# A change to a kernel

A Trainium2 kernel in raw Bass. Each change is traced through the code before it is run; then its result is given, and at the end why.

## The kernel

This version passes the check below. Parts that the changes do not touch are left out, as marked.

~~~python
from contextlib import ExitStack
import concourse.bass as bass
from concourse import mybir
ALU = mybir.AluOpType
ACT = mybir.ActivationFunctionType
F32 = mybir.dt.float32
BF16 = mybir.dt.bfloat16
I32 = mybir.dt.int32
AX_X = mybir.AxisListType.X
P = 128
SRC_BITS = 14
LO_BITS = 7
BIG = float(2.0 ** 100)
# ... lines 14 to 17 left out
def center(v, link, agg, bias, squares, col, blocks):
    _, _, width = agg.shape
    link(v.tensor_tensor(agg, agg, bias[:, :].unsqueeze(1).broadcast_to([P, blocks, width]), ALU.add))
# ... lines 21 to 57 left out
def adj_ffn_kernel(nc, x, adj, item_feat, W_item, b_item, W_user, b_user, W_gat, att_src, att_dst, b_gat,
                   ln_gamma, ln_beta, W1, b1, W2, b2, edge_index, out):
    N, D = x.shape
# ... lines 61 to 74 left out
    LOADS = [5] * 6 + [4] * 12
    assert sum(LOADS) == KT
    LOFF = [sum(LOADS[:c]) for c in range(len(LOADS))]
    NLD = len(LOADS)
    LW = max(LOADS) * 32
    CHUNKS = LOADS
    assert sum(CHUNKS) == KT
    COFF = [sum(CHUNKS[:c]) for c in range(len(CHUNKS))]
    NCH = len(CHUNKS)
    PER = NCH // NLD
# ... lines 85 to 87 left out
    assert NLD % NRAW == 0 and NCH % NT == 0
    EC = E // P
    HC = EC // 2
    VH = 736
    VC = 2 * VH
    UC = 480
    NBLK = NB * BATCH // P
# ... lines 95 to 99 left out
    NTRI = BATCH // P * TPB // TRI
    ROWS_AS = NTRI * PARTS * HEADS
    TINY = float(2.0 ** -126)
    OUT_OF_LIST = 131072
    EMPTY = 200 << SRC_BITS
    HIST_FROM = 11
    HIST_N = 22
# ... lines 107 to 117 stand in the diff
    lanes_dram = nc.dram_tensor("edge_lanes", [NBLK, CAP], BF16).ap()
    with ExitStack() as ctx:
        def sb(name, shape, dt=F32):
            return ctx.enter_context(nc.sbuf_tensor(name, shape, dt))
        def pb(name, shape, dt=F32):
            return ctx.enter_context(nc.psum_tensor(name, shape, dt))
        ident = sb("ident", [P, P])
        identb = sb("identb", [P, P], BF16)
        ones = sb("ones", [P, P])
        iota_lane = sb("iota_lane", [P, P], BF16)
        lane_col = sb("lane_col", [P, 1])
        iota_blk = sb("iota_blk", [P, NBLK])
# ... lines 130 to 132 left out
        left_count = sb("left_count", [P, 1], I32)
        source = sb("source", [P, NBLK * TPB], I32)
# ... lines 135 to 137 left out
        slot = hsb("slot", [P, UC], I32)
        pay = hsb("pay", [P, UC], I32)
# ... lines 140 to 147 left out
        def psem(name):
            return prep.enter_context(nc.semaphore(name))
        edge_x = psb("edge_x", [P, HC], I32)
        edge_y = psb("edge_y", [P, HC], I32)
        bufA = psb("bufA", [P, HC], I32)
        bufB = psb("bufB", [P, HC], I32)
        bufC = psb("bufC", [P, HC], I32)
        valid = psb("valid", [P, VC], I32)
        codeB = psb("codeB", [P, VC], I32)
# ... lines 157 to 168 left out
        both = psb("both", [P, PAIRS])
        hist_ps = prep.enter_context(nc.psum_tensor("hist_ps", [NBLK, P], F32))
        base_ps = prep.enter_context(nc.psum_tensor("base_ps", [P, NBLK], F32))
        s_ld = psem("edges_loaded")
        s_free = psem("edge_buffers_free")
        s_ldy = psem("second_destinations_loaded")
        s_ldx = psem("second_sources_loaded")
        s_const = psem("constants_ready")
        s_prep = psem("prep_step")
        s_hot = psem("onehots_ready")
        s_side = psem("lane_sides_ready")
        s_cum = psem("running_counts_read")
        s_step = psem("counts_parted")
# ... lines 182 to 192 stand in the diff
            def step(ins, width=0):
                n[0] += 1
                ins.then_inc(s_prep, 1)
                yield 0.1 + width / 960.0
                dve.wait_ge(s_prep, n[0])
            def compact(key, shift, length, spare, marks, kept):
                for bit in compact_stages(length):
# ... lines 200 to 204 left out
                    if not last:
                        yield from step(v.scalar_tensor_tensor(out=spare[:, nxt:length], in0=marks[:, nxt:length],
                                                               scalar=0.0, in1=shift[:, nxt:length],
                                                               op0=ALU.is_equal, op1=ALU.mult), length - nxt)
                        if length - bit > nxt:
                            yield from step(v.copy_predicated(spare[:, nxt:length - bit], marks[:, nxt + bit:length],
                                                              shift[:, nxt + bit:length]), length - nxt - bit)
                    yield from step(v.copy_predicated(key[:, 0:m], marks[:, bit:bit + m], key[:, bit:bit + m]), m)
                    spare, shift = shift, spare
            invalid, holes = bufA[:, :].bitcast(F32), bufB[:, :].bitcast(F32)
            for h, (code, src) in enumerate(((edge_x, edge_y), (edge_y, edge_x))):
# ... lines 216 to 219 left out
                yield from step(v.tensor_scalar(invalid, code[:, :], float(N), None, ALU.is_ge), HC / 2)
                yield from step(v.tensor_tensor_scan(holes, invalid, invalid, 0.0, ALU.add, ALU.max), HC)
                yield from step(v.scalar_tensor_tensor(out=bufC[:, :], in0=invalid, scalar=0.0, in1=holes,
                                                       op0=ALU.is_equal, op1=ALU.mult), HC)
                yield from step(v.tensor_scalar(nval[:, h:h + 1], holes[:, HC - 1:HC], -1.0, float(HC),
                                                ALU.mult, ALU.add))
                yield from step(v.tensor_scalar(code[:, :], code[:, :], SRC_BITS, None, ALU.logical_shift_left), HC / 2)
                if h == 1:
                    dve.wait_ge(s_ldx, 16)
                yield from step(v.tensor_scalar(src[:, :], src[:, :], float(N - 1), None, ALU.min), HC / 2)
                yield from step(v.tensor_tensor(code[:, :], code[:, :], src[:, :], ALU.bitwise_or), HC)
                if h == 0:
                    v.nop().then_inc(s_free, 1)
                yield from compact(code[:, :], bufC[:, :], HC, bufB[:, :], bufA[:, :], VH)
                yield from step(v.tensor_copy(valid[:, h * VH:(h + 1) * VH], code[:, 0:VH]), VH / 2)
                if h == 0:
                    v.nop().then_inc(s_free, 1)
            dve.wait_ge(s_const, 1)
            dst_i, work, live_i, clamped_i, loose_i = (t[:, 0:VC] for t in (bufA, bufB, bufC, edge_x, edge_y))
# ... lines 239 to 243 left out
            yield from step(v.scalar_tensor_tensor(out=clamped, in0=work, scalar=float(N - 1), in1=live,
                                                   op0=ALU.is_ge, op1=ALU.mult), VC)
            yield from step(v.scalar_tensor_tensor(out=loose, in0=work, scalar=float(N - 1), in1=live,
                                                   op0=ALU.is_lt, op1=ALU.mult), VC)
            yield from step(v.tensor_scalar(dst_i, valid[:, :], SRC_BITS, None, ALU.logical_shift_right), VC / 2)
            yield from step(v.tensor_scalar(dst_i, dst_i, float(N), None, ALU.min), VC / 2)
# ... lines 250 to 253 left out
            yield from step(v.scalar_tensor_tensor(out=blk_edge[:, :], in0=clamped, scalar=float(P), in1=work,
                                                   op0=ALU.mult, op1=ALU.add), VC)
            yield from step(v.memset(side_lane[:, 0, 0, :], 0.0))
            yield from step(v.memset(hot_blk[:, 0, 0, :], 0.0))
            v.nop().then_inc(s_z, 1)
            fixed, holes2, shift2, marks2 = dst_i.bitcast(F32), work.bitcast(F32), live_i, clamped_i
            yield from step(v.tensor_scalar(fixed, loose, 0.0, None, ALU.is_equal), VC / 2)
            yield from step(v.tensor_tensor_scan(holes2, fixed, fixed, 0.0, ALU.add, ALU.max), VC)
            yield from step(v.tensor_tensor(shift2, loose, holes2, ALU.mult), VC)
            yield from step(v.tensor_scalar(nval[:, 2:3], holes2[:, VC - 1:VC], -1.0, float(VC), ALU.mult, ALU.add))
            yield from compact(codeB[:, :], shift2, VC, dst_i, marks2, UC)
# ... lines 265 to 271 stand in the diff
            yield from step(v.tensor_scalar(c[6], short, SRC_BITS + LO_BITS, None, ALU.logical_shift_right), UC / 2)
            yield from step(v.tensor_scalar(c[6], c[6], float(NBLK - 1), None, ALU.min), UC / 2)
            yield from step(v.tensor_scalar(live2, iota_col[:, 0:UC], nval[:, 2:3], None, ALU.is_lt), UC / 2)
# ... lines 275 to 289 stand in the diff
            yield from step(v.tensor_scalar(second, second, float(SHARE), None, ALU.mult))
            v.nop().then_inc(s_tot, 1)
            yield "bases"
            dve.wait_ge(s_base, 1)
            yield from step(v.tensor_scalar(base[:, :], base_ps[:, :], float(MOST), None, ALU.min))
# ... lines 295 to 304 stand in the diff
            yield from step(v.scalar_tensor_tensor(out=rank, in0=rank, scalar=float(SHARE), in1=same,
                                                   op0=ALU.mult, op1=ALU.subtract), UC)
            yield from step(v.tensor_tensor(rank, rank, keep, ALU.mult), UC)
            yield from step(v.tensor_tensor(rank, rank, same, ALU.add), UC)
            yield from step(v.scalar_tensor_tensor(out=keep, in0=rank, scalar=float(CAP), in1=live2,
                                                   op0=ALU.is_le, op1=ALU.mult), UC)
            yield from step(v.tensor_tensor_scan(count, live2, keep, 0.0, ALU.add, ALU.subtract), UC)
            yield from step(v.scalar_tensor_tensor(out=same, in0=blk_of, scalar=float(CAP), in1=rank,
                                                   op0=ALU.mult, op1=ALU.add), UC)
            yield from step(v.tensor_scalar(same, same, float(-(P * CAP + 1 + OUT_OF_LIST)), None, ALU.add), UC / 2)
            yield from step(v.tensor_tensor(same, same, keep, ALU.mult), UC)
            yield from step(v.tensor_scalar(slot[:, :], same, float(OUT_OF_LIST), None, ALU.add), UC / 2)
            v.nop().then_inc(s_slot, 1)
            yield from step(v.tensor_scalar(nval[:, 0:2], nval[:, 0:2], float(-VH), 0.0, ALU.add, ALU.max))
            yield from step(v.tensor_scalar(nval[:, 2:3], nval[:, 2:3], float(-UC), 0.0, ALU.add, ALU.max))
# ... lines 320 to 332 stand in the diff
        with setup:
            def ssb(name, shape, dt=F32):
                return setup.enter_context(nc.sbuf_tensor(name, shape, dt))
            def sem(name):
                return setup.enter_context(nc.semaphore(name))
            items = ssb("items", [P, KT, D])
            items_rest = ssb("items_rest", [RES, D])
            items_t = ssb("items_t", [P, 2, 4, P])
# ... lines 341 to 347 left out
            empties = ssb("empties", [P, NBLK * TPB], I32)
# ... lines 349 to 363 left out
            def _(sp):
                sp.dma_start(edge_x[:, :], e_halves[1, 0]).then_inc(s_ld, 16)
                sp.dma_start(edge_y[:, :], e_halves[0, 0]).then_inc(s_ld, 16)
# ... lines 367 to 382 left out
            def _(pool):
# ... lines 384 to 386 left out
                nc.gpsimd.iota(iota_blk[:, :], [[1, NBLK]], base=P, channel_multiplier=0,
# ... lines 388 to 394 left out
                nc.gpsimd.memset(ones[:, :], 1.0).then_inc(s_pool, 1)
# ... lines 396 to 401 left out
                nc.gpsimd.affine_select(out=tri[:, :], in_=ones[:, :], compare_op=ALU.is_gt, fill=0.0, base=0,
                                        pattern=[[1, P]], channel_multiplier=-1).then_inc(s_pool, 1)
                pool.wait_ge(s_pool, 12)
                pool.nop().then_inc(s_const, 1)
# ... lines 406 to 414 left out
                pool.dma_start(edge_y[:, :], e_halves[1, 1]).then_inc(s_ldy, 16)
# ... lines 416 to 480 left out
            def _(dve):
                n = [0]
                v = nc.vector
                def link(ins):
                    n[0] += 1
                    ins.then_inc(s_dve, 1)
# ... lines 487 to 492 left out
                run_prep(prep_chain, 40.0)
# ... lines 494 to 497 left out
        with one:
            def osb(name, shape, dt=F32):
                return one.enter_context(nc.sbuf_tensor(name, shape, dt))
            def sem(name):
                return one.enter_context(nc.semaphore(name))
# ... lines 503 to 514 left out
            y = osb("y", [P, 4, D])
            yT = osb("yT", [P, BATCH])
            rows = osb("rows", [P, 2, 4, ROW])
            ignored = osb("ignored", [P, 2, 4, D], BF16)
            eps_col = osb("eps_col", [P, 1])
            total = osb("total", [P, 2, 4])
            minus = osb("minus", [P, 2, 4])
            spread = osb("spread", [P, 2, 4])
# ... lines 523 to 530 stand in the diff
            y_ps = one.enter_context(nc.psum_tensor("y_ps", [P, 4, P], F32))
            row_ps = one.enter_context(nc.psum_tensor("row_ps", [P, 4, ROW], F32))
            s_raw = [sem(f"adj_loaded{k}") for k in range(NRAW)]
            s_turn = sem("adj_turned")
            s_mm = sem("chunk_multiplied")
            s_rawr = sem("rest_loaded")
            s_turnr = sem("rest_turned")
            s_mmr = sem("rest_multiplied")
# ... lines 539 to 548 left out
            s_relu = sem("relu_done")
            s_rt = sem("r_turned")
            s_x1 = sem("x1_ready")
            s_y = sem("y_ready")
            s_yt = sem("y_turned")
            s_ytc = sem("yT_copied")
            s_row = sem("rows_projected")
            s_rowc = sem("rows_copied")
# ... lines 557 to 562 stand in the diff
            s_lists = sem("lists_loaded")
            s_rows2 = sem("lane_rows_ready")
            s_lanes = sem("lane_rows_stored")
            s_past = sem("waits_passed")
            def wait(eng, s, value):
                if not isinstance(value, int) or value > 0:
                    eng.wait_ge(s, value)
            def wait_alone(eng, s, value):
                wait(eng, s, value)
                if not isinstance(value, int):
                    eng.nop().then_inc(s_past, 1)
            def batches(eng, body, tail=None):
                for i in range(3):
                    body(i, i % 2)
                with eng.Fori(0, (NB - 4) // 2) as k:
# ... lines 578 to 580 left out
                if tail is not None:
# ... lines 582 to 604 left out
            def _(pool):
# ... lines 606 to 608 left out
                for j in range(UC):
# ... lines 610 to 612 left out
                pool.wait_ge(s_scat, 16 * UC)
# ... lines 614 to 620 left out
            def _(sp):
                def body(i, par):
                    last = isinstance(i, int) and i == NB - 1
                    n_rows = LAST_ROWS if last else BATCH
                    u0 = i * BATCH
                    def rows_of(t, n, i):
                        at = i * BATCH
                        return t[at:at + n, :] if isinstance(at, int) else t[bass.ds(at, n), :]
                    if isinstance(i, int) and i == 0:
                        sp.wait_ge(s_zero, 1)
                    wait_alone(sp, s_x1, i - 1)
                    whole_x, over_x = divmod(n_rows, P)
                    sp.dma_start(xt[:, par, 0:whole_x, :],
                                 rows_of(x, whole_x * P, i).rearrange("(t p) f -> p t f", p=P)).then_inc(s_x[par], 16)
                    if over_x:
                        sp.dma_start(xt[0:over_x, par, whole_x, :], x[u0 + whole_x * P:u0 + n_rows, :]
                                     ).then_inc(s_x[par], 16)
                    wait_alone(sp, s_turnr, i)
                    load_rows(sp, i, raw_rest[:, :, 0:RES], slice(KT * P, NI), s_rawr)
                    for c in range(NLD):
                        load_span(sp, i, c, (0, 1))
                batches(sp, body)
            @block.tensor
            def _(pe):
# ... lines 645 to 672 left out
                def body(i, par, hist=None):
                    first = isinstance(i, int) and i == 0
                    cols = LAST_COLS if isinstance(i, int) and i == NB - 1 else BATCH
                    wait(pe, s_relu, i - 1)
                    pe.wait_ge(s_turnr, i + 1)
                    nc.tensor.matmul(acc[par][:, 0:cols], h_rest[:, :], turned_rest[0:RES, 0:cols // 32, :], start=True, stop=False,
                                     skip_group_check=True).then_inc(s_mmr, 1)
                    for c, nb in enumerate(CHUNKS):
                        pe.wait_ge(s_turn, i * NCH + c + 1)
                        t = turned[:, c % NT, 0:GR * 32 * nb].rearrange("p (g b r) -> p g b r", g=GR, b=nb)
                        for b in range(nb):
                            mm = nc.tensor.matmul(acc[par][:, 0:cols], h_items[:, COFF[c] + b, :], t[:, 0:cols // 32, b, :],
                                                  start=False, stop=False, skip_group_check=True)
                        mm.then_inc(s_mm, 1)
                        if hist is not None:
                            histogram(*hist, c)
                        if c == 2 and not first:
                            turn_r(i)
                        if c == 5:
                            pe.wait_ge(s_u, i + 1)
                            wait(pe, s_utc, i)
                            for k in range(4):
                                mm = nc.tensor.transpose(u_ps[:, k, :], u[:, k, :], ident[:, :])
                            mm.then_inc(s_ut, 1)
                        if c == 12 and not first:
                            turn_y(i)
                        if c == 14 and not first:
                            project(i)
                    pe.wait_ge(s_utc, i + 1)
                    nc.tensor.matmul(acc[par][:, 0:cols], w_userT[:, :], uT[:, 0:cols], start=False, stop=True,
                                     skip_group_check=True).then_inc(s_wu, 1)
# ... lines 704 to 709 left out
                with pe.Fori(0, (BASE_AFTER - 2) // 2) as k:
# ... lines 711 to 714 left out
                with pe.Fori(0, (HIST_FROM - 1 - BASE_AFTER) // 2) as k:
                    body(k * 2 + BASE_AFTER + 1, 1)
                    body(k * 2 + BASE_AFTER + 2, 0)
# ... lines 718 to 720 left out
                for i in range(HIST_FROM, NB):
                    body(i, i % 2, ((i - HIST_FROM) * HIST_N, HIST_N if i < NB - 1 else HIST_LAST))
                pe.wait_ge(s_left, 1)
                nc.tensor.matmul(base_ps[:, 0:1], ones[:, :], nval[:, 4:5], start=True, stop=True).then_inc(s_leftp, 1)
# ... lines 725 to 728 left out
            def _(act):
                def relu(i, par):
                    act.wait_ge(s_wu, i)
                    wait(act, s_rt, i - 1)
                    nc.scalar.activation(rT[:, :], acc[par][:, :], ACT.Relu, bias=bias_user[:, 0:1]).then_inc(s_relu, 1)
                def deviate(src, which, value):
                    for k in range(4):
                        ins = nc.scalar.activation(ignored[:, 0, k, :], src[:, k, :], ACT.Identity,
                                                   accum_out=total[:, which, k:k + 1])
                    ins.then_inc(s_sum, 1)
                    wait_alone(act, s_sum, value)
                    nc.scalar.activation(minus[:, which, :], total[:, which, :], ACT.Copy, scale=-1.0 / D
                                         ).then_inc(s_mean, 1)
                    wait_alone(act, s_mean, value)
                    for k in range(4):
                        ins = nc.scalar.activation(ignored[:, 1, k, :], src[:, k, :], ACT.Square,
                                                   bias=minus[:, which, k:k + 1],
                                                   accum_out=spread[:, which, k:k + 1])
                    ins.then_inc(s_sq, 1)
                    wait_alone(act, s_sq, value)
                    nc.scalar.activation(dev[:, which, :], spread[:, which, :], ACT.Sqrt, bias=eps_col[:, :],
                                         scale=1.0 / D).then_inc(s_dev, 1)
                def normalize(dst, src, which, value):
                    act.wait_ge(s_inv, value)
                    for k in range(4):
                        ins = nc.scalar.activation(dst[:, k, :], src[:, k, :], ACT.Identity,
                                                   bias=shift[:, which, k:k + 1], scale=rdev[:, which, k:k + 1])
                    return ins
# ... lines 757 to 774 left out
                def sides(i, c):
                    if c < 0:
                        i, c = i - 1, c + NCH
                    if not isinstance(i, int) or i < HIST_FROM:
                        return
                    g0, n = (i - HIST_FROM) * HIST_N, HIST_N if i < NB - 1 else HIST_LAST
                    for g in range(g0 + c * n // NCH, g0 + (c + 1) * n // NCH):
                        act.wait_ge(s_hist, max(g - NSIDE, -1) + 3)
                        for j in range(HG):
# ... lines 784 to 791 stand in the diff
                    if first:
                        act.wait_ge(s_zero, 1)
                    for c in range(0, 3):
                        load(i, c)
                    act.wait_ge(s_x[par], half(i, par) * 16 + 16 + (16 if isinstance(i, int) and i == NB - 1 else 0))
                    deviate(xt[:, par, :, :], 0, 1 if first else i * 2)
                    for c in range(3, 5):
                        load(i, c)
                    if not first:
                        relu(i, 1 - par)
                    load(i, 5)
                    normalize(u, xt[:, par, :, :], 0, 1 if first else i * 2).then_inc(s_u, 1)
                    for c in range(6, 9):
                        load(i, c)
                    act.wait_ge(s_ut, i + 1)
                    wait(act, s_wu, i)
                    nc.scalar.activation(uT[:, :], u_ps[:, :, :], ACT.Copy).then_inc(s_utc, 1)
                    load(i, 9)
                    if not first:
                        act.wait_ge(s_x1, i)
                        deviate(x1[:, 1 - par, :, :], 1, i * 2 + 1)
                    for c in range(10, 13):
                        load(i, c)
                    if not first:
                        normalize(y, x1[:, 1 - par, :, :], 1, i * 2 + 1).then_inc(s_y, 1)
                        act.dma_start(dram_rows(x1_dram, i), x1[:, 1 - par, :, :]).then_inc(s_x1st[1 - par], 16)
                    for c in range(13, 16):
                        load(i, c)
                    if not first:
                        turn_out(i)
                    for c in range(16, 18):
                        load(i, c)
                    if not first:
                        rows_out(i, 1 - par)
                def tail(i, par):
                    for c in range(SIDE_LAG):
                        sides(i, c - SIDE_LAG)
                    relu(i, 1)
                    act.wait_ge(s_x1, i)
                    deviate(x1[:, 1, :, :], 1, i * 2)
                    normalize(y, x1[:, 1, :, :], 1, i * 2).then_inc(s_y, 1)
                    act.dma_start(dram_rows(x1_dram, i), x1[:, 1, :, :]).then_inc(s_x1st[1], 16)
                    turn_out(i)
                    rows_out(i, 1)
                    for k in range(2):
# ... lines 837 to 847 stand in the diff
                tail(NB, 0)
            @block.vector
            def _(dve):
                v = nc.vector
                at = [0, 0]
                def link(ins):
                    at[1] += 1
                    ins.then_inc(s_dve, 1)
# ... lines 856 to 864 left out
                    dve.wait_ge(s_x[par], half(i - 1, par) * 16 + 16 + (16 if isinstance(i, int) and i == NB else 0))
                    v.tensor_tensor(x1[:, par, :, :], r_ps[:, :, :], xt[:, par, :, :], ALU.add).then_inc(s_x1, 1)
                def onehots(g0, n, c):
                    for idx in range(c * n // NCH, (c + 1) * n // NCH):
                        dve.wait_ge(s_hist, g0 + idx + 1 if not isinstance(g0 + idx, int) or g0 + idx else 2)
                        for j in range(HG):
                            at_e = (g0 + idx) * HG + j
                            edge = blk_edge[:, at_e:at_e + 1] if isinstance(at_e, int) else blk_edge[:, bass.ds(at_e, 1)]
# ... lines 873 to 881 stand in the diff
                    last = isinstance(i, int) and i == NB - 1
                    if first:
                        v.memset(xt[:, :, :, :], 0.0)
                        v.memset(eps_col[:, :], LN_EPS)
                        v.memset(raw_rest[:, :, :], 0.0).then_inc(s_zero, 1)
                    wait(dve, s_mmr, i)
                    dve.wait_ge(s_rawr, (i + 1) * 16 + (16 if last else 0))
                    v.transpose(turned_rest[:, :, :].rearrange("p g r -> p (g r)"),
                                raw_rest[:, :, :].rearrange("p g r -> p (g r)")).then_inc(s_turnr, 1)
                    for c, nb in enumerate(CHUNKS):
                        n = (LAST_COLS if last else BATCH) * nb
                        wait(dve, s_mm, i * NCH + c - NT + 1)
                        ld, piece = divmod(c, PER)
                        if piece == 0:
                            extra = 64 * (ld // NRAW + 1) if last else 0
                            dve.wait_ge(s_raw[ld % NRAW], (i * (NLD // NRAW) + ld // NRAW + 1) * 64 + extra)
                        groups = n // (32 * nb)
                        span = raw[:, ld % NRAW, 0:GR * 32 * LOADS[ld]].rearrange("p (g w) -> p g w", g=GR)
                        v.transpose(turned[:, c % NT, 0:n].rearrange("p (g w) -> p g w", g=groups),
                                    span[:, 0:groups, piece * nb * 32:(piece + 1) * nb * 32]).then_inc(s_turn, 1)
# ... lines 902 to 908 stand in the diff
                            add_x(i, 1 - par)
                        if c == 10 and not first:
                            invert(1, i * 2 + 1)
                def tail(i, par):
                    at[0], at[1] = (NB - 1) * 2 + 1, 0
                    add_x(i, 1)
                    invert(1, i * 2)
# ... lines 916 to 922 left out
                    dve.wait_ge(s_leftp, 1)
                    v.tensor_copy(left_count[:, :], base_ps[:, 0:1])
                    dve.wait_ge(s_cum, 1)
                    v.tensor_tensor(stepped[:, 1:P], sided[:, 1:P], sided[:, 0:P - 1], ALU.subtract
                                    ).then_inc(s_step, 1)
                    v.tensor_tensor(stepped[:, 0:1], sided[:, 0:1], sided[:, P - 1:P], ALU.add).then_inc(s_step, 1)
                    dve.wait_ge(s_clamp, 1)
# ... lines 930 to 937 stand in the diff
                    body(k * 2 + HIST_FROM + 1, 0, (k * (2 * HIST_N) + HIST_N, HIST_N))
                body(NB - 1, 1, ((NB - 1 - HIST_FROM) * HIST_N, HIST_LAST))
                tail(NB, 0)
        prep.close()
        pass_one.close()
        UB = BATCH // P
        UT = UB * TPB
# ... lines 945 to 951 left out
        NX = 4
# ... lines 953 to 960 left out
        assert NB % PAIR == 0
        two = ExitStack()
        with two:
            def tsb(name, shape, dt=F32):
                return two.enter_context(nc.sbuf_tensor(name, shape, dt))
            def sem(name):
                return two.enter_context(nc.semaphore(name))
# ... lines 968 to 1283 left out
            def _(act):
# ... lines 1285 to 1313 left out
                def mask(i, k):
# ... lines 1315 to 1318 left out
                    nc.scalar.activation(maskT[:, i % 2, k * TP8:(k + 1) * TP8, :], hotT[:, i % 2, k * TP8:(k + 1) * TP8, :],
                                         ACT.Copy, bias=-BIG, scale=BIG).then_inc(s_mask, 1)
                def gelu(i, f):
# ... lines 1322 to 1325 left out
                    nc.scalar.activation(hidden[:, i % NHB, f, 0:cols_of(i)], hid_ps[:, 0:cols_of(i)], ACT.Gelu,
                                         bias=b1_sb[:, e, k:k + 1]).then_inc(s_gelu, 1)
                def body(i):
# ... lines 1329 to 1344 left out
                    if group is not None:
# ... lines 1346 to 1365 left out
                    if coming is not None:
# ... lines 1367 to 1378 left out
            def _(dve):
                v = nc.vector
                steps = [0]
                def link(ins):
                    steps[0] += 1
                    ins.then_inc(s_dve, 1)
# ... lines 1385 to 1398 left out
                def hots(i):
                    dve.wait_ge(s_bc[i % 2], (i // 2 + 1) * 16)
                    v.tensor_scalar(hotT[:, i % 2, :, :].rearrange("q t p -> q (t p)"), lane_bc[:, i % 2, :],
                                    lane_col[:, 0:1], None, ALU.is_equal).then_inc(s_hotT, 1)
# ... lines 1403 to 1432 left out
                def sums(i):
# ... lines 1434 to 1438 left out
                    v.nop().then_inc(s_nd, 1)
                    dve.wait_ge(s_dve, steps[0])
                def maxima(i, tri):
                    dve.wait_ge(s_mask, i * NTP + (tri * TRI + TRI - 1) // TP8 + 1)
                    for h in range(HEADS):
                        n = i * MX + tri * HEADS + h
                        dve.wait_ge(s_as, n + 1)
                        v.tensor_tensor_reduce(
                            out=junk[:, h, :], in0=as_ps[n % NAS][:, 0:TRI * P],
                            in1=maskT[:, i % 2, tri * TRI:(tri + 1) * TRI, :].rearrange("q t p -> q (t p)"),
                            scale=1.0, scalar=-BIG, op0=ALU.add, op1=ALU.max,
                            accum_out=mx[:, tri // 2, tri % 2, h:h + 1]).then_inc(s_mx, 1)
# ... lines 1451 to 1500 left out
                def combine(i, b):
# ... lines 1502 to 1504 left out
                    for e in range(EXP):
                        ins = v.scalar_tensor_tensor(out=x1u[:, i % NX, b, :], in0=bank_of(i * UB + b)[:, e, :],
                                                     scalar=gate[:, i % PAIR * UB + b, e:e + 1], in1=x1u[:, i % NX, b, :],
                                                     op0=ALU.mult, op1=ALU.add)
                        if e < EXP - 1:
                            link(ins)
                        else:
                            ins.then_inc(s_comb, 1)
# ... lines 1513 to 1515 left out
                link(v.tensor_scalar(no_clamp[:, :], clamp_count[:, :], 0.0, -BIG, ALU.is_equal, ALU.mult))
# ... lines 1517 to 1522 left out
                def constants():
# ... lines 1524 to 1532 left out
                    link(v.nop())
# ... lines 1534 to 1539 left out
                def body(i):
# ... lines 1541 to 1553 left out
                    if group is not None:
# ... lines 1555 to 1564 left out
                    if group is not None:
# ... lines 1566 to 1576 left out
                    if behind:
                        sums(i - 1)
# ... lines 1579 to 1582 left out
                    if coming is not None:
# ... lines 1584 to 1594 left out
        with every:
# ... lines 1596 to 1599 left out
            def sem(name):
                return every.enter_context(nc.semaphore(name))
            all_src = gsb("all_src", [P, EC], I32)
            all_dst = gsb("all_dst", [P, EC], I32)
            col_src = gsb("col_src", [P, 1], I32)
# ... lines 1605 to 1663 left out
            def wait_alone(eng, s, value):
                eng.wait_ge(s, value)
                eng.nop().then_inc(s_past, 1)
            def each_block(eng, body):
                with eng.Fori(0, FULL) as b:
# ... lines 1669 to 1688 left out
                    def body(b, n):
                        sp.wait_ge(s_gfree, b + 1)
                        yb = yT_dram[b // 4] if isinstance(b, int) else yT_dram[bass.ds(b // 4, 1)].rearrange(
                            "a p c -> p (a c)")
                        at = (b % 4) * P
                        yb = yb[:, at:at + P] if isinstance(b, int) else yb[:, bass.ds(at, P)]
                        sp.dma_start(gy[:, :], yb).then_inc(s_gyx, 16)
                        sp.dma_start(gx1[0:n, :], lanes_of(x1_dram, b, n)).then_inc(s_gyx, 16)
                    each_block(sp, body)
            @block.gpsimd
            def _(pool):
                left = pool.value_load(left_count[0:1, 0:1], min_val=0, max_val=E)
                with pool.If(left > 0):
                    nc.gpsimd.iota(node_id[:, :], [[P, NBLK]], base=0, channel_multiplier=1,
                                   allow_small_or_imprecise_dtypes=True).then_inc(s_gid, 1)
                    with pool.Fori(0, ALL_COLS) as k:
# ... lines 1705 to 1709 left out
            def _(pe):
                left = pe.value_load(left_count[0:1, 0:1], min_val=0, max_val=E)
                with pe.If(left > 0):
                    with pe.Fori(0, ALL_COLS) as k:
                        pe.wait_ge(s_gdiag, k + 1)
                        nc.tensor.matmul(wide_ps[:, :, :], ones[:, :], diag[:, 0:HEADS, :], start=True, stop=True)
                        nc.tensor.matmul(dst_ps[:, :], ones[:, :], diag[:, HEADS, :], start=True, stop=True
                                         ).then_inc(s_gwide, 1)
                        with pe.Fori(0, NBLK) as b:
# ... lines 1719 to 1730 left out
                    def body(b, n):
                        pe.wait_ge(s_gyx, (b + 1) * 32)
                        for f in range(EXP * HALF_FF):
                            e, k = divmod(f, HALF_FF)
                            mm = nc.tensor.matmul(ghid_ps[f // 4][:, f % 4, :], gw1[:, e, k * P:(k + 1) * P], gy[:, :],
                                                  start=(f % 4 == 0), stop=True, skip_group_check=True)
                        mm.then_inc(s_ghm, 1)
                        pe.wait_ge(s_gha, b + 1)
                        nc.tensor.matmul(gout_ps[:, :, :], ones[0:1, :], gb2[:, :], start=True, stop=False,
                                         skip_group_check=True)
                        for e in range(EXP):
                            for k in range(HALF_FF):
                                mm = nc.tensor.matmul(gout_ps[:, e, :], ghid[:, e * HALF_FF + k, :], gw2[:, e, k, :],
                                                      start=False, stop=(k == HALF_FF - 1), skip_group_check=True)
                        mm.then_inc(s_gex, 1)
                    each_block(pe, body)
            @block.scalar
            def _(act):
                left = act.value_load(left_count[0:1, 0:1], min_val=0, max_val=E)
                with act.If(left > 0):
                    with act.Fori(0, ALL_COLS) as k:
                        with act.Fori(0, NBLK) as b:
# ... lines 1753 to 1758 left out
                    def body(b, n):
                        act.wait_ge(s_ghm, b + 1)
                        for f in range(EXP * HALF_FF):
                            e, k = divmod(f, HALF_FF)
                            ins = nc.scalar.activation(ghid[:, f, :], ghid_ps[f // 4][:, f % 4, :], ACT.Gelu,
                                                       bias=gb1[:, e, k:k + 1])
                        ins.then_inc(s_gha, 1)
                        act.wait_ge(s_gsq, b + 1)
                        nc.scalar.activation(gcol[:, 3, :], gcol[:, 2, :], ACT.Sqrt).then_inc(s_gsd, 1)
                        act.wait_ge(s_gge, b + 1)
                        nc.scalar.activation(gexps[:, :, :], gcmp[:, :, :], ACT.Exp).then_inc(s_ggd, 1)
                        act.wait_ge(s_gcols, b + 1)
                        act.dma_start(lanes_of(out, b, n), gx1[0:n, :]).then_inc(s_gout, 16)
# ... lines 1772 to 1774 left out
            def _(dve):
                v = nc.vector
                at = [0, 0]
                def link(ins):
                    at[1] += 1
                    ins.then_inc(s_dve, 1)
                    dve.wait_ge(s_dve, at[0] + at[1])
                left = dve.value_load(left_count[0:1, 0:1], min_val=0, max_val=E)
                with dve.If(left > 0):
                    dve.wait_ge(s_gin, 16 * G_LOADS)
                    dve.wait_ge(s_gid, 1)
                    link(v.tensor_scalar(all_src[:, :], all_src[:, :], float(N - 1), None, ALU.min))
# ... lines 1787 to 1794 left out
                    with dve.Fori(0, ALL_COLS) as k:
# ... lines 1796 to 1802 left out
                        v.nop().then_inc(s_gdiag, 1)
# ... lines 1804 to 1806 left out
                        v.nop().then_inc(s_past, 1)
                        assert at[1] == COL_LINKS
                        with dve.Fori(0, NBLK) as b:
# ... lines 1810 to 1837 left out
                    assert GOT == BLK_LINKS, GOT
                    AFTER = ALL_COLS * (COL_LINKS + NBLK * BLK_LINKS) + SETUP
                    v.memset(gx1[:, :], 0.0).then_inc(s_gfree, 1)
                    def body(b, n):
                        at[0], at[1] = b * G_TAIL_LINKS + AFTER, 0
                        sums = run_sum[:, b:b + 1, :] if isinstance(b, int) else run_sum[:, bass.ds(b, 1), :]
                        link(v.tensor_scalar(gexps[:, :, :], sums[:, :, HE:ND], 1e-16, None, ALU.add))
                        link(v.reciprocal(gexps[:, :, :], gexps[:, :, :]))
                        h4 = "p b (h k) -> p b h k"
                        link(v.tensor_tensor(gagg[:, :, :].rearrange(h4, h=HEADS), sums[:, :, 0:HE].rearrange(h4, h=HEADS),
                                             gexps[:, :, :].unsqueeze(3).broadcast_to([P, 1, HEADS, EXP]), ALU.mult))
                        center(v, link, gagg[:, :, :], gbg, gsq, gcol, 1).then_inc(s_gsq, 1)
                        dve.wait_ge(s_gsd, b + 1)
                        rank_scores(v, link, gagg[:, :, :], ggamma, gbeta, gcol, gscore, gorder, gcmp, 1
                                    ).then_inc(s_gge, 1)
                        dve.wait_ge(s_ggd, b + 1)
                        link(share_gates(v, link, gorder, gexps, gcol, ggate[:, :, :], 1))
                        dve.wait_ge(s_gyx, (b + 1) * 32)
                        dve.wait_ge(s_gex, b + 1)
                        for e in range(EXP):
                            ins = v.scalar_tensor_tensor(out=gx1[:, :], in0=gout_ps[:, e, :], scalar=ggate[:, 0, e:e + 1],
                                                         in1=gx1[:, :], op0=ALU.mult, op1=ALU.add)
                            if e < EXP - 1:
                                link(ins)
                            else:
                                ins.then_inc(s_gcols, 1)
                        dve.wait_ge(s_gout, (b + 1) * 16)
                        v.nop().then_inc(s_gfree, 1)
                    each_block(dve, body)
                    assert at[1] == G_TAIL_LINKS, at[1]
# ... lines 1868 to 1885 left out
~~~

## The check

Each version is built for the chip and then run in the instruction-level simulator with its race detector on. The run must end, and the outputs must be finite and agree with the reference within bounds. A version can fail by a data race, a semaphore race, a deadlock, NaN or inf, wrong values, a read of memory that it has not written, or a refusal by the build. The simulator fills memory that was never written with NaN and refuses most reads of bytes that still belong to an earlier tile.

## Change 1, to the kernel above

~~~diff
--- before.py
+++ after.py
@@ -107,11 +107,15 @@
     NSIDE = 3
     SIDE_LAG = 2
     HIST_LAST = VC // HG - (NB - 1 - HIST_FROM) * HIST_N
-    BASE_AFTER = 6
+    BASE_AFTER = 8
+    COUNT_FROM = (7, 9)
+    READY_BY = (7, 7)
+    NSAME = 4
     PAIRS = NBLK // 2
     SHARE = 4096
     MOST = 2000
     ROUND = float(3 * 2 ** 22)
+    SECOND = 0.5 - 0.5 / SHARE
     assert NBLK % 2 == 0 and MOST + UC < SHARE and MOST > CAP
     assert VC % (2 * HG) == 0 and HIST_N % 2 == 0 and HIST_LAST > 0
     lists = nc.dram_tensor("edge_lists", [NBLK * CAP, 1], I32).ap()
@@ -182,11 +186,19 @@
         s_clamp = psem("counts_turned")
         s_hist = psem("onehots_used")
         s_z = psem("histogram_cleared")
+        s_pair = psem("pairs_ready")
+        s_both = psem("pairs_counted")
+        s_same = psem("pair_members_ready")
+        s_ranked = psem("pair_ranked")
         s_tot = psem("totals_ready")
         s_base = psem("bases_ready")
         s_left = psem("leftover_ready")
         s_leftp = psem("leftover_summed")
         s_slot = psem("slots_ready")
+        members = [bufC[:, k * UC:(k + 1) * UC].bitcast(F32) for k in range(NSAME)]
+        apart = [edge_y[:, k * UC:(k + 1) * UC].bitcast(F32) for k in range(2)]
+        pair_of = edge_y[:, 2 * UC:3 * UC].bitcast(F32)
+        assert NSAME * UC <= HC
         e_halves = edge_index.rearrange("a (p h c) -> a h p c", p=P, h=2)
         def prep_steps(dve, v):
             n = [0]
@@ -265,7 +277,6 @@
             c = [b[:, k * UC:(k + 1) * UC] for b in (bufA, bufB) for k in range(HC // UC)]
             blk_of, live2, same, count = (c[k].bitcast(F32) for k in range(4))
             rank, keep = c[4].bitcast(F32), c[5].bitcast(F32)
-            pair_of, share = c[6].bitcast(F32), c[7].bitcast(F32)
             short = codeB[:, 0:UC]
             yield from step(v.tensor_scalar(pay[:, :], short, (1 << (SRC_BITS + LO_BITS)) - 1, None,
                                             ALU.bitwise_and), UC / 2)
@@ -275,15 +286,13 @@
             yield from step(v.scalar_tensor_tensor(out=blk_of, in0=live2, scalar=float(P), in1=c[6],
                                                    op0=ALU.mult, op1=ALU.add), UC)
             yield from step(v.tensor_scalar(keep, blk_of, float(P + PAIRS), None, ALU.is_ge), UC / 2)
-            yield from step(v.scalar_tensor_tensor(out=pair_of, in0=keep, scalar=float(-PAIRS), in1=blk_of,
+            yield from step(v.scalar_tensor_tensor(out=pair_of, in0=keep, scalar=SECOND - PAIRS, in1=blk_of,
                                                    op0=ALU.mult, op1=ALU.add), UC)
-            yield from step(v.tensor_scalar(share, keep, 1.0 / SHARE - 1.0, 1.0, ALU.mult, ALU.add), UC / 2)
             yield from step(v.memset(rank, 0.0), UC / 2)
+            v.nop().then_inc(s_pair, 1)
+            yield "pairs"
+            dve.wait_ge(s_both, PAIRS)
             first, second = tot[:, 0:PAIRS], tot[:, PAIRS:NBLK]
-            for b in range(PAIRS):
-                yield from step(v.scalar_tensor_tensor(out=same, in0=pair_of, scalar=iota_blk[:, b:b + 1], in1=share,
-                                                       op0=ALU.is_equal, op1=ALU.mult,
-                                                       accum_out=both[:, b:b + 1]), UC)
             yield from step(v.tensor_scalar(first, both[:, :], ROUND, None, ALU.add))
             yield from step(v.tensor_scalar(first, first, -ROUND, None, ALU.add))
             yield from step(v.tensor_tensor(second, both[:, :], first, ALU.subtract))
@@ -295,10 +304,12 @@
             yield from step(v.scalar_tensor_tensor(out=both[:, :], in0=base[:, PAIRS:NBLK], scalar=1.0 / SHARE,
                                                    in1=base[:, 0:PAIRS], op0=ALU.mult, op1=ALU.add))
             for b in range(PAIRS):
-                yield from step(v.scalar_tensor_tensor(out=same, in0=pair_of, scalar=iota_blk[:, b:b + 1], in1=share,
-                                                       op0=ALU.is_equal, op1=ALU.mult), UC)
-                yield from step(v.tensor_tensor_scan(count, same, same, both[:, b:b + 1], ALU.add, ALU.max), UC)
-                yield from step(v.copy_predicated(rank, same.bitcast(I32), count), UC)
+                dve.wait_ge(s_same, b + 1)
+                member = members[b % NSAME]
+                yield from step(v.tensor_tensor_scan(count, member, member, both[:, b:b + 1], ALU.add, ALU.max), UC)
+                v.copy_predicated(rank, member.bitcast(I32), count).then_inc(s_ranked, 1)
+                yield 0.1 + UC / 960.0
+                dve.wait_ge(s_ranked, b + 1)
             yield from step(v.tensor_scalar(same, rank, -0.305, ROUND, ALU.add, ALU.add), UC / 2)
             yield from step(v.tensor_scalar(same, same, -ROUND, None, ALU.add), UC / 2)
             yield from step(v.tensor_tensor(rank, rank, same, ALU.subtract), UC)
@@ -320,13 +331,15 @@
             yield from step(v.tensor_reduce(nval[:, 3:4], nval[:, 0:3], AX_X, ALU.add))
             yield from step(v.tensor_tensor(nval[:, 4:5], nval[:, 3:4], count[:, UC - 1:UC], ALU.add))
             v.nop().then_inc(s_left, 1)
+        credit = [0.0]
         def run_prep(steps, budget):
-            spent = 0.0
-            while spent < budget:
+            credit[0] += budget
+            while credit[0] > 0.0:
                 cost = next(steps, None)
-                if cost is None or cost == "bases":
+                if cost is None or cost in ("pairs", "bases"):
+                    credit[0] = 0.0
                     return False
-                spent += cost
+                credit[0] -= cost
             return True
         prep_chain = prep_steps(nc.vector, nc.vector)
         setup = ExitStack()
@@ -523,8 +536,8 @@
             dev = osb("dev", [P, 2, 4])
             rdev = osb("rdev", [P, 2, 4])
             shift = osb("shift", [P, 2, 4])
-            PREP_US = 1.1
-            RANK_US = 0.9
+            PREP_US = 1.52
+            RANK_US = 1.5
             acc = [one.enter_context(nc.psum_tensor(f"acc{k}", [P, BATCH], F32)) for k in range(2)]
             u_ps = one.enter_context(nc.psum_tensor("u_ps", [P, 4, P], F32))
             r_ps = one.enter_context(nc.psum_tensor("r_ps", [P, 4, P], F32))
@@ -557,6 +570,7 @@
             s_x1st = [sem(f"x1_stored{k}") for k in range(2)]
             s_ytst = sem("yT_stored")
             s_rowst = [sem(f"rows_stored{k}") for k in range(2)]
+            s_apart = sem("pair_distances_ready")
             s_dve = sem("vector_step")
             s_scat = sem("edges_scattered")
             s_zero = sem("rest_cleared")
@@ -784,8 +798,32 @@
                             ins = nc.scalar.activation(side_lane[:, g % NSIDE, j, :], iota_lane[:, :], ACT.Sign,
                                                        bias=lane_edge[:, g * HG + j:g * HG + j + 1])
                         ins.then_inc(s_side, 1)
+                def member(b, out, **sums):
+                    ins = nc.scalar.activation(apart[b % 2], pair_of, ACT.Abs, bias=iota_blk[:, b:b + 1], scale=-1.0)
+                    ins.then_inc(s_apart, 1)
+                    aparts[0] += 1
+                    act.wait_ge(s_apart, aparts[0])
+                    return nc.scalar.activation(out, apart[b % 2], ACT.Relu, bias=ones[:, 0:1], scale=-2.0, **sums)
+                aparts = [0]
+                counting = [(COUNT_FROM[0], c) for c in range(COUNT_FROM[1], NLD)] + [(BASE_AFTER, c) for c in range(NLD)]
+                ranking = [(i, c) for i in range(BASE_AFTER + 1, HIST_FROM) for c in range(NLD)]
+                def share_of(places, place):
+                    k = places.index(place)
+                    return range(k * PAIRS // len(places), (k + 1) * PAIRS // len(places))
+                def pairs(i, c):
+                    if (i, c) == COUNT_FROM:
+                        act.wait_ge(s_pair, 1)
+                    if (i, c) in counting:
+                        for b in share_of(counting, (i, c)):
+                            member(b, members[b % NSAME], accum_out=both[:, b:b + 1]).then_inc(s_both, 1)
+                    if (i, c) in ranking:
+                        for b in share_of(ranking, (i, c)):
+                            if b >= NSAME:
+                                act.wait_ge(s_ranked, b - NSAME + 1)
+                            member(b, members[b % NSAME]).then_inc(s_same, 1)
                 def load(i, c):
                     load_span(act, i, c, (2, 3))
+                    pairs(i, c)
                     sides(i, c - SIDE_LAG)
                 def body(i, par):
                     first = isinstance(i, int) and i == 0
@@ -837,11 +875,8 @@
                         act.wait_ge(s_x1st[k], NB // 2 * 16)
                         act.wait_ge(s_rowst[k], NB // 2 * 16)
                     act.wait_ge(s_ytst, NB * 16)
-                for i in range(3):
+                for i in range(HIST_FROM):
                     body(i, i % 2)
-                with act.Fori(0, (HIST_FROM - 3) // 2) as k:
-                    body(k * 2 + 3, 1)
-                    body(k * 2 + 4, 0)
                 act.wait_ge(s_z, 1)
                 for i in range(HIST_FROM, NB):
                     body(i, i % 2)
@@ -873,9 +908,12 @@
                             ins = v.tensor_scalar(hot_blk[:, idx % 2, j, :], iota_tail[:, :], edge, None, ALU.is_equal)
                         ins.then_inc(s_hot, 1)
                 going = [True]
-                def prepare(i):
-                    if going[0] or i > BASE_AFTER:
-                        going[0] = run_prep(prep_chain, RANK_US if i > BASE_AFTER else PREP_US)
+                def prepare(i, c):
+                    if (i, c) <= READY_BY:
+                        if going[0]:
+                            going[0] = run_prep(prep_chain, 1e9 if (i, c) == READY_BY else PREP_US)
+                    elif i > BASE_AFTER and going[0]:
+                        going[0] = run_prep(prep_chain, RANK_US)
                 def body(i, par, hist=None):
                     first = isinstance(i, int) and i == 0
                     at[0], at[1] = (0, 0) if first else ((i - 1) * 2 + 1, 0)
@@ -902,7 +940,7 @@
                         if hist is not None:
                             onehots(*hist, c)
                         else:
-                            prepare(i)
+                            prepare(i, c)
                         if c == 3:
                             invert(0, 1 if first else i * 2)
                         if c == 6 and not first:
@@ -930,8 +968,9 @@
                     v.tensor_scalar(clamp_count[:, :], base_ps[:, :], 0.5, None, ALU.mult)
                 for i in range(HIST_FROM):
                     body(i, i % 2)
-                    if i == BASE_AFTER and going[0]:
-                        going[0] = run_prep(prep_chain, 1e9)
+                    if i == BASE_AFTER:
+                        run_prep(prep_chain, 1e9)
+                        going[0] = True
                 run_prep(prep_chain, 1e9)
                 with dve.Fori(0, (NB - 1 - HIST_FROM) // 2) as k:
                     body(k * 2 + HIST_FROM, 1, (k * (2 * HIST_N), HIST_N))
~~~

### Trace

1. Hunks, in order.
 - Constants: `BASE_AFTER` 6→8, `COUNT_FROM=(7,9)`, `READY_BY=(7,7)`, `NSAME=4`, `SECOND`.
 - Semaphores `s_pair`, `s_both`, `s_same`, `s_ranked`; `members` over `bufC`, `apart` and `pair_of` over `edge_y`.
 - Prep generator: `share` goes, `pair_of` gets `SECOND`, the counting loop leaves VectorE, and a `"pairs"` stop appears.
 - Ranking loop: VectorE waits on `s_same` and increments `s_ranked`.
 - `run_prep` keeps `credit`; `PREP_US` is 1.52, `RANK_US` 1.5; `s_apart` is new.
 - ScalarE: `member`, `pairs`, a call in `load`, and bodies 0..10 unrolled.
 - VectorE: `prepare(i, c)` and the resume after body 8.

2. Are the new arithmetic values right? For a first-half block, `pair_of` = 128+b, so Abs(iota − pair) = 0 and Relu(1 − 0) = 1. For a second-half block the distance is 0.5 − 2^-13, giving 2^-12 = 1/SHARE. The neighbour below gives 0.5 + 2^-13, so Relu of a negative, 0. With values below 256 and a step of 2^-13, 21 bits suffice in fp32. Dead entries hold c[6] < NBLK, at least one whole unit from 128. The masks match the removed `is_equal * share`.

3. Do the aliases collide? `bufC` last served as `shift2` in the second `compact`, and `edge_y` as `loose`, both consumed by completed `step`s before `v.nop().then_inc(s_pair, 1)`. ScalarE waits `s_pair` at (7,9). `pair_of` is written by VectorE under a `step` before that nop. `iota_blk` and `ones` come under `s_const`, which VectorE waited for. `c[6]` stays in bufB. No stale read appears.

4. Is `apart[b % 2]` overwritten while still read? Abs b follows Relu b−2 on ScalarE, and Abs b−1, issued after that Relu, has been waited for through `act.wait_ge(s_apart, aparts[0])`. ScalarE is strict FIFO, as the Trainium skill's PSUM page states, so Relu b−2 is past. In ranking, `members[b % 4]` is guarded by `act.wait_ge(s_ranked, b - NSAME + 1)`. In counting nobody reads members.

5. PE loops: the second prints `(HIST_FROM-1-BASE_AFTER)//2` = 1 trip, bodies 9 and 10. The first takes 3 trips; its body lines are left out, but two bodies per trip from 3 would give 3..8. Parity of 9 is 1, which matches.

6. Counting phase: can ScalarE at (7,9) wait on VectorE for ever? In body 7, by c=7 at the latest, VectorE has run the chain up to `"pairs"`. Reaching it needs loads up to c=7, issued before ScalarE blocks at 9. After body 8, VectorE waits `s_both >= PAIRS`; ScalarE ends counting at (8,17), and all of body 8's transposes are already issued. That closes.

7. Ranking phase: VectorE now waits mid-batch for members which ScalarE makes at fixed places. ScalarE places: k = 0..35, with (9,0)=0 and (10,0)=18; pair b comes at the k where (k+1)*PAIRS//36 > b. VectorE emits under budget: 1.5 per chunk, after two 0.1 steps (base min, `both`), then per pair 0.6 + 0.6 = 1.2. So pair b is begun in the chunk k where 1.5(k+1) first exceeds 0.2 + 1.2b.

8. PAIRS is not printed. KT = 78 puts the item count near 10000, but user count is hidden. 36 chunks × 1.5 = 54; 40 pairs × 1.2 = 48, plus roughly 6 for the closing steps, fits 54. NB = 20 also fits the histogram with HG = 8: 184 − 8×22 = 8 = `HIST_LAST`. PAIRS = 40 is the reading used.

9. What bounds ScalarE inside one body? Loads 6.. follow `normalize(u, ...)`, which waits `s_inv` for value i*2, given by VectorE's `invert(0, ...)` at c==3, after that chunk's `prepare`. Loads 10.. need `s_x1` (c==6); loads 13.. need the c==10 invert. So VectorE in `prepare(i, c)` with c ≤ 3 may only need places up to (i,5).

10. Body 9 by hand. b=0: place 0, VectorE chunk 0. b=1: place 1, chunk 0; ScalarE reaches load 1 freely. b=5: place 5, chunk 4. b=6: place 6, chunk 4, after invert. b=11: place 10, chunk 8, after add_x. b=13: place 12, chunk 10, just allowed. b=14: place 13, chunk 11, invert(1) done. b=17: place 16, chunk 13, PE has c==12. Body 9 drains, but VectorE's lead over ScalarE grows to three places.

11. Body 10. b=20: place 18, chunk 16, after PE's c==14. b=23: place 21 = (10,3), chunk 18 = (10,0). b=25: place 23 = (10,5), chunk 20 = (10,2), still before normalize. b=26: (k+1)*40//36 at k=23 is 26, so pair 26 belongs to k=24 = (10,6). VectorE: 0.2 + 1.2×26 = 31.4, and the credit through chunk 20 is 1.5×21 = 31.5, so credit is 0.1 > 0 and `run_prep` calls `next` again in (10,2).

12. That `next` emits `dve.wait_ge(s_ranked, 26)` and then `dve.wait_ge(s_same, 27)` on VectorE, in c=2 of body 10. Increment 27 of `s_same` is at ScalarE's (10,6), behind `act.wait_ge(s_inv, 20)`. Value 20 comes from `invert(0, 20)` at c==3 of body 10, behind VectorE's wait in its in-order queue. Neither can move. The body of `invert` is left out, but its value argument and count order are printed. This is a cycle on every schedule.

13. Does the verdict lean on PAIRS = 40 only? With 32, b=8 sits at place 10 while VectorE meets it at chunk 6, before `add_x`, which ScalarE needs before load 10: also a cycle. With 56, b=30 sits at place 19 and waits for pair 26, which VectorE completes in chunk 20, whose load ScalarE issues afterwards: also a cycle. Only values near 44 to 48 would slip through.

14. Remaining: ScalarE unrolling gives integer `i` where a register stood, a form already used for 0..2 and 11 on. `s_z` precedes `s_pair`, so its later wait closes. Operands of the two activations are SBUF fp32 with per-partition bias columns, which are legal.

15. Weighing: no race, stale byte or wrong value was found. The fault met first is the circular wait in body 10 between `s_same` 27 and `s_inv` 20. The forecast is a hang, with the hidden PAIRS as the main doubt.

Verdict before the run: it deadlocks (chance of passing: 14 in 100).

### Result

The version deadlocked.

~~~text
DeadlockException: Deadlock detected!
simulate(): machine quiescent with 45 timeline(s) still parked — deadlock:
  core 0 I-12074: parked on SemWait { wait: SyncWait { sync_type: semaphore, id: 115, ant_name: Some("pair_members_ready"), wait_mode: sem_ge_imm, wait_value: Some(27), wait_reg: None }, receive_overhead_ns: 7 }
  core 0 I-2563: parked on SemWait { wait: SyncWait { sync_type: semaphore, id: 136, ant_name: Some("adj_turned"), wait_mode: sem_ge_reg, wait_value: None, wait_reg: Some("SP_tmp_2560") }, receive_overhead_ns: 0 }
  core 0 I-3682: parked on SemWait { wait: SyncWait { sync_type: semaphore, id: 136, ant_name: Some("adj_turned"), wait_mode: sem_ge_imm, wait_value: Some(184), wait_reg: None }, receive_overhead_ns: 29 }
[cut]
~~~

## Trying a fix

Steps 11 and 12 found this fault. The message's `pair_members_ready` wait for 27 is `s_same` for pair 26; the separate `adj_turned` 184 is PE awaiting chunk 3 of body 10. `RANK_US = 1.5` outruns `share_of`; VectorE's budget must follow ScalarE's quota per place. The message is cut.

~~~diff
--- before.py
+++ after.py
@@ -538,5 +538,5 @@
             shift = osb("shift", [P, 2, 4])
             PREP_US = 1.52
-            RANK_US = 1.5
+            RANK_US = PAIRS * 2 * (0.1 + UC / 960.0) / ((HIST_FROM - 1 - BASE_AFTER) * NLD)
             acc = [one.enter_context(nc.psum_tensor(f"acc{k}", [P, BATCH], F32)) for k in range(2)]
             u_ps = one.enter_context(nc.psum_tensor("u_ps", [P, 4, P], F32))
~~~

With `PAIRS` at 40, the budget becomes 48/36, about 1.33 per chunk. Pair 26 then begins at place 23, (10,5), after `invert(0, ...)`, and VectorE leads a member's place by at most one. The copy of pair b-4 still precedes the place of pair b, so `s_ranked` cannot close a cycle the other way. The closing steps fall to the run after body 10. Left-out waits and a hidden later fault remain the risk, judged moderate to small. Chance of passing: 85 in 100.

The patched version passed the check.

The run met no cycle, race or wrong value in the simulator; the patched version was not run on a chip. The patch cures the fault, since VectorE's budget now follows the rate at which `share_of` spreads the pairs. The masks stay on ScalarE. Against the budget of 1.5 it puts a pair's ranking up to four chunks later (three for pair 26), and more closing steps fall after body 10. No assert ties consumer to producer.

## Why change 1 failed

Where two in-order engines feed each other, a wait may stand only where all that its producer must first get from the waiting engine, directly or through another engine, was issued ahead of it. That rests on the printed program order and on the Trainium skill's PSUM page, by which VectorE and ScalarE queues are strict FIFO, so the cycle would hang a chip as well (not run). Before the change VectorE made the masks itself, so the ranking loop waited on no other engine.

The trace in hindsight. The forecast was right, and steps 11 and 12 decided it: the wait value and the chunk match the message, and the place follows from `share_of`.

One point of step 13 is wrong. It says "pair 26, which VectorE completes in chunk 20"; its scan falls there, but the `copy_predicated` follows at 0.2 + 31.2 + 0.6 = 32.0, above 31.5, so it falls in chunk 21, (10,3). The cycle claimed there for 56 pairs still stands.

Step 8's 40 pairs was a reading, since the shapes are left out. The result supports it: 38 pairs or fewer would park no later than the wait for 26, and 41 or more would place pair 26 by (10,5). Step 8's budget was a little low: the printed closing steps sum to 6.6, so the chain comes to 54.8 against 54, and the last steps would fall to `run_prep(prep_chain, 1e9)` after body 10.

Step 12 rested on the left-out body of `invert`. The wait parked at 27 agrees with it, and so does the pass of the patched version, but the printed lines do not show the wait on which ScalarE stood.

To carry over. When work is moved to a second in-order engine and handed over at fixed places in an unrolled loop, compute for each item the producer's place and the consumer's place. Then check that no wait the producer must pass first is fed from behind the consumer's wait.
